# A change to a kernel

A Trainium2 kernel in Tile. Each change is traced through the code before it is run; then its result is given, and at the end why.

## The inputs

From the reference program:

~~~python
kernel_name = 'mk_xattn_ffn_d2_seqx_r4_4ac187'
~~~

The reference program's inputs, by name, type and shape:

~~~text
x: float32 [4, 1024, 256]
ctx_1024: float32 [4, 64, 256]
L0_xattn_conv_w: float32 [4, 256, 256]
L0_xattn_conv_b: float32 [256]
L0_ffn_routing_W: float32 [8, 256]
L0_ffn_expert_bias: float32 [8]
L0_ffn_sW1: float32 [256, 128]
L0_ffn_sb1: float32 [128]
L0_ffn_sW2: float32 [128, 256]
L0_ffn_sb2: float32 [256]
L0_ffn_rW1: float32 [8, 256, 128]
L0_ffn_rb1: float32 [8, 128]
L0_ffn_rW2: float32 [8, 128, 256]
L0_ffn_rb2: float32 [8, 256]
L1_xattn_Wq: float32 [256, 1024]
L1_xattn_bq: float32 [1024]
L1_xattn_Wk: float32 [256, 1024]
L1_xattn_bk: float32 [1024]
L1_xattn_Wv: float32 [256, 1024]
L1_xattn_bv: float32 [1024]
L1_xattn_Wo: float32 [1024, 256]
L1_xattn_bo: float32 [256]
L1_ffn_Wr: float32 [256, 8]
L1_ffn_W1: float32 [8, 256, 384]
L1_ffn_W2: float32 [8, 384, 256]
L1_ffn_W3: float32 [8, 256, 384]
~~~

## The kernel

This version passes the check below. Parts that the changes do not touch are left out, as marked.

~~~python
import math
from contextlib import ExitStack
import concourse.bass as bass
import concourse.tile as tile
from concourse import mybir
from concourse._compat import with_exitstack
from concourse.masks import make_identity
F32 = mybir.dt.float32
I32 = mybir.dt.int32
AF = mybir.ActivationFunctionType
ALU = mybir.AluOpType
AX = mybir.AxisListType
P = 128
B, T, D = 4, 1024, 256
NC = D // P
S = 64
GT = 4
GN = GT * P
E = 8
CONV = 512
RATE = 4
COMP = S // RATE
HEADS, HD = 16, 64
HP = HEADS // 2
HK = HEADS * S
HID = 384
NH = HID // P
EPS = 1e-5
OFF_M, OFF_VO = 0, NC * HK
OFF_W3, OFF_W2, EXPERT = NC * HID, 2 * NC * HID, 2 * NC * HID + NH * D
SLOT = max(OFF_VO + HP * D, 2 * EXPERT)
WHY = "worked out from counts, which cannot leave these bounds"
N = B * T
CAP = N + P
# ... lines 35 to 46 stand in the diff
    tc: tile.TileContext,
    x: bass.AP,
    mem: bass.AP,
    conv_w: bass.AP,
# ... lines 51 to 72 left out
    out: bass.AP,
):
    nc = tc.nc
    const = ctx.enter_context(tc.tile_pool(name="const", bufs=1))
# ... lines 77 to 107 stand in the diff
    def load_group(b, h):
        xs = work0.tile([P, GT, D], F32, tag="xs", name=f"xs_{b}_{h}", bufs=3)
        lo, end = (COMP, CONV) if h == 0 else (CONV + S, T)
        full = (GT - 1) * P
        nc.sync.dma_start(xs[:, : GT - 1, :], x[b, lo : lo + full, :].rearrange("(j p) d -> p j d", p=P))
        nc.sync.dma_start(xs[: end - lo - full, GT - 1, :], x[b, lo + full : end, :])
        if h == 1:
            nc.sync.dma_start(xs[P - S :, GT - 1, :], mem[b])
        nc.sync.dma_start(xres[b][h], rows[b, h])
        xs_tiles[b, h] = xs
# ... lines 118 to 144 stand in the diff
    for e in range(1, E):
        nc.gpsimd.memset(before[:, e, :e], 1.0)
    wr_1 = const.tile([P, NC, E], F32, tag="wr_1", name="wr_1")
# ... lines 148 to 156 stand in the diff
    nc.gpsimd.memset(tri, 1.0)
    nc.gpsimd.affine_select(
        out=tri, in_=tri, compare_op=ALU.is_gt, fill=0.0, base=0, pattern=[[1, P]], channel_multiplier=-1
    )
    cap_c = const.tile([P, GT, E], F32, tag="cap_c", name="cap_c")
# ... lines 162 to 165 left out
    tile_n = const.tile([P, TILES], F32, tag="tile_n", name="tile_n")
    nc.gpsimd.tensor_copy(tile_n, tile_i)
    row_i = const.tile([P, 1], I32, tag="row_i", name="row_i")
    nc.gpsimd.iota(row_i, [[0, 1]], base=0, channel_multiplier=1)
    row_n = const.tile([P, 1], F32, tag="row_n", name="row_n")
    nc.gpsimd.tensor_copy(row_n, row_i)
# ... lines 172 to 178 stand in the diff
        rstd = small.tile([P, GT], F32, tag="rstd", name=f"rstd_{name}", bufs=4)
        n = len(parts)
        if min(parts) < P:
            nc.vector.memset(mv, 0.0)
# ... lines 183 to 191 stand in the diff
        if on_act:
            shift = small.tile([P, GT], F32, tag="shift", name=f"shift_{name}", bufs=4)
            nc.vector.scalar_tensor_tensor(shift[:, :n], mv[:, :n, 0], -1.0, rstd[:, :n], ALU.mult, ALU.mult)
            for j, p in enumerate(parts):
# ... lines 196 to 205 left out
    def transposed(xn, name, pool, tag="xnT"):
        xnT = pool.tile([P, NC, GN], F32, tag=tag, name=f"xnT_{name}")
        for c in range(NC):
            tr = mm_tile(f"tr_{name}_{c}")
            for j in range(GT):
                nc.tensor.transpose(tr[:, j * P : (j + 1) * P], xn[:, j, c * P : (c + 1) * P], ident)
            nc.scalar.copy(xnT[:, c, :], tr)
        return xnT
    def gate_logits(xnT, w, name):
        ps = mm_tile(f"gl_{name}")
        for j in range(GT):
            for c in range(NC):
                nc.tensor.matmul(
                    ps[:, j * E : (j + 1) * E],
                    xnT[:, c, j * P : (j + 1) * P],
                    w[:, c, :],
                    start=(c == 0),
# ... lines 223 to 229 stand in the diff
        aj = a.unsqueeze(2).to_broadcast([P, GT, E, E])
        ae = a.unsqueeze(3).to_broadcast([P, GT, E, E])
        nc.vector.tensor_tensor(gt, aj, ae, ALU.is_gt)
        nc.vector.tensor_tensor(eq, aj, ae, ALU.is_equal)
# ... lines 234 to 240 stand in the diff
    def unordered(inst, group):
# ... lines 242 to 263 stand in the diff
            nc.gpsimd.memset(self.taken[0], 0.0)
            self.last_off = sum(offsets)
            self.off_c = self.keep([1, E], "off_c")
            for e in range(E):
                nc.gpsimd.memset(self.off_c[:, e : e + 1], float((offsets + [0])[e]))
        def zero_spare(self):
# ... lines 270 to 282 stand in the diff
        yield
        cum = small.tile([P, GT, E], F32, tag="cum", name=f"cum_{name}")
        total = layer.keep([P, E], f"taken_{g}_")
        taken = layer.taken[-1]
# ... lines 287 to 293 left out
        ps = o_tile(f"rank_{name}")[:, : GT * E]
# ... lines 295 to 302 left out
        slot = small.tile([P, GT, 2], I32, tag="slot", name=f"slot_{name}", bufs=3)
        nc.vector.tensor_copy(slot, layer.row_of[:, g])
        yield
        for j in range(GT):
            with tc.issue_after(last_rstd[-1].ins):
                for k in range(2):
# ... lines 309 to 408 stand in the diff
        nc.vector.tensor_tensor(z, s, s, ALU.mult)
        nc.vector.tensor_scalar(q, z, 1.0 / 17.0, None, ALU.mult)
# ... lines 411 to 507 stand in the diff
            for c in range(NC):
                nc.tensor.matmul(
                    ps, w[:, c, pr * P : (pr + 1) * P], ctxT[:, c, :], start=(c == 0), stop=(c == NC - 1)
                )
            nc.scalar.activation(dst[:, pr, :], ps, AF.Identity, bias=bT[:, pr : pr + 1])
            yield
# ... lines 514 to 519 stand in the diff
            wq[:, :, : D - 1], wq[:, :, : D - 1], last.to_broadcast([P, HP, D - 1]), ALU.subtract
        )
        nc.vector.tensor_copy(wq[:, :, D - 1 :], biases[:, 0, :].unsqueeze(2))
        slots = big.rearrange("p (b n) -> p b n", b=B)
        for pr in range(0, HP, 2):
            for part in range(NC):
                off = OFF_M + part * HK
                for hh in range(2):
                    at = slice(hh * HD, (hh + 1) * HD)
                    ps = mm_tile(f"m_{pr}_{part}_{hh}")
# ... lines 530 to 534 left out
                    src = ps.rearrange("p (g b s) -> p g b s", g=2, b=B)
                    heads = slots[:, :, off + pr * P : off + (pr + 2) * P]
# ... lines 537 to 548 stand in the diff
                    ps = mm_tile(f"vo_{b}_{pr}_{hh}")
                    for g in range(2):
# ... lines 551 to 564 left out
    def at_prep(pool, b, h):
        name = f"b{b}{h}"
        xg = xres[b][h]
        xn = pool.tile([P, GT, D], F32, tag="xn", name=f"xn_{name}")
        layernorm(xn, xg, [P] * GT, name)
        nc.vector.memset(xn[:, :, D - 1 :], 1.0)
        yield
        ready[1, b, h] = transposed(xn, name, pool)
    def at_scores(pool, b, h, j):
        name = f"{b}{h}{j}"
        xnT = ready[1, b, h]
        L = pool.tile([P, HEADS, S], F32, tag="L", name=f"L_{name}", bufs=5)
        mx = small.tile([P, HEADS], F32, tag="mx", name=f"mx_{name}", bufs=4)
        sm = small.tile([P, HEADS], F32, tag="sm", name=f"sm_{name}", bufs=4)
        for half in range(2):
# ... lines 580 to 608 left out
        for half in range(2):
# ... lines 610 to 616 left out
        xg = xres[b][h]
        po = o_tile(f"ao_{b}{h}{j}")
# ... lines 619 to 627 left out
    def load_experts(n):
        for i in range(2):
            e = 2 * n + i
            def part(lo, k, f):
                at = n * SLOT + i * EXPERT + lo
                return big[:, at : at + k * f].rearrange("p (c f) -> p c f", f=f)
            nc.sync.dma_start(part(0, NC, HID), W1[e].rearrange("(c p) f -> p c f", p=P))
            nc.sync.dma_start(part(OFF_W3, NC, HID), W3[e].rearrange("(c p) f -> p c f", p=P))
            nc.sync.dma_start(part(OFF_W2, NH, D), W2[e].rearrange("(k p) d -> p k d", p=P))
    def l1_route(pool, b, h):
# ... lines 638 to 644 stand in the diff
        xnT = transposed(xn, name, pool, "xnrT")
        yield
        lg = small.tile([P, GT, E], F32, tag="lg", name=f"lg_{name}")
        nc.vector.tensor_copy(lg, gate_logits(xnT, wr_1, name))
        yield
        scatter = route_group(layer1, g, lg, xn, name)
        for _ in range(3):
# ... lines 652 to 663 left out
    def tile_table(layer, pool):
        ps = o_tile("counts")[:, :E]
# ... lines 666 to 669 left out
        behind = layer.behind
# ... lines 671 to 674 left out
        tiles_of = pool.tile([P, E], F32, tag="tiles_of", name="tiles_of")
        more = pool.tile([P, E, N // P], F32, tag="more", name="more")
        starts = tile_n[:, : N // P].unsqueeze(1).to_broadcast([P, E, N // P])
        nc.vector.scalar_tensor_tensor(
            more, starts, float(P), count.unsqueeze(2).to_broadcast([P, E, N // P]), ALU.mult, ALU.is_lt
# ... lines 680 to 706 stand in the diff
            prod[:1], past[:1], layer.off_c.unsqueeze(1).to_broadcast([1, TILES, E]), ALU.mult
# ... lines 708 to 733 stand in the diff
        rows, offs, exs = {}, {}, {}
        def fetch(i):
            if i % step == 0:
# ... lines 737 to 743 stand in the diff
            exs[i] = xt[:, D:]
            tr = mm_tile(f"xtr_{i}")[:, :D]
            for c in range(NC):
                nc.tensor.transpose(tr[:, c * P : (c + 1) * P], xt[:, c * P : (c + 1) * P], ident)
            xT = pool.tile([P, NC, P], F32, tag="xT", name=f"xT_{i}")
            nc.scalar.copy(xT.rearrange("p c t -> p (c t)"), tr)
            return xT
        def up(i, xT):
            ps_h, ps_g = mm_tile(f"h_{i}")[:, :HID], mm_tile(f"g_{i}")[:, :HID]
            for ps, lo in ((ps_h, 0), (ps_g, OFF_W3)):
                for c in range(NC):
                    w = big[:, bass.ds(offs[i] + lo + c * HID, HID)]
                    nc.tensor.matmul(ps, xT[:, c, :], w, start=(c == 0), stop=(c == NC - 1))
            sig = pool.tile([P, HID], F32, tag="usig", name=f"usig_{i}")
            u = pool.tile([P, HID], F32, tag="u", name=f"u_{i}")
            nc.scalar.activation(sig, ps_h, AF.Sigmoid)
            nc.vector.tensor_tensor(u, ps_h, sig, ALU.mult)
            nc.vector.tensor_tensor(u, u, ps_g, ALU.mult)
            return u
        def down(i, u):
            tr = mm_tile(f"utr_{i}")[:, :HID]
            for k in range(NH):
                nc.tensor.transpose(tr[:, k * P : (k + 1) * P], u[:, k * P : (k + 1) * P], ident)
            uT = pool.tile([P, NH, P], F32, tag="uT", name=f"uT_{i}")
            nc.scalar.copy(uT.rearrange("p k t -> p (k t)"), tr)
            return uT
# ... lines 770 to 772 left out
            wt = small.tile([P, 2], F32, tag="wt", name=f"wt_{i}", bufs=3)
# ... lines 774 to 789 left out
        ahead = 3
        xts = {i: fetch(i) for i in range(ahead)}
        xTs = {0: turn(0, xts.pop(0))}
        us, uTs = {}, {}
# ... lines 794 to 804 left out
    ready = {}
    order = [(b, h) for b in range(B) for h in range(2)]
    setup_stack = ctx.enter_context(ExitStack())
    sp = setup_stack.enter_context(tc.tile_pool(name="setup", bufs=1, side="right"))
    def kv_weight(w, name):
        t = spare(B - 1, 0, NC * HK).rearrange("p (c f) -> p c f", c=NC)
        nc.sync.dma_start(t, w.rearrange("(c p) f -> p c f", p=P))
        return t
    def qo_weight(w, name):
        t = sp.tile([P, HP, D], F32, tag="wqo", name=name)
        nc.sync.dma_start(t, w.rearrange("(g p) d -> p g d", p=P))
        return t
    def setup():
        biases = sp.tile([P, 3, HP], F32, tag="biases", name="biases")
        for i, bT in enumerate((bqT, bkT, bvT)):
            nc.sync.dma_start(biases[:, i, :], bT)
        cn = sp.tile([P, 2, D], F32, tag="kvT", name="cn")
        nc.sync.dma_start(cn, mem.rearrange("(k b) s d -> (b s) k d", b=2))
        wk, wq = kv_weight(Wk, "wk"), qo_weight(WqT, "wq")
# ... lines 824 to 839 stand in the diff
    cw = spare(0, 0, RATE * NC * D).rearrange("p (r c o) -> p r c o", r=RATE, c=NC)
    nc.gpsimd.dma_start(cw, conv_w.rearrange("r (c p) o -> p r c o", p=P))
    cb = spare(2, 5 * D, D)[: B * COMP]
    nc.gpsimd.dma_start(cb, conv_b.partition_broadcast(B * COMP))
    comp = spare(2, 4 * D, D)[: B * COMP]
    def compress():
        layernorm(old, old, [P] * 2, "old")
# ... lines 847 to 857 stand in the diff
                po[: B * COMP, :],
                oldT[:, c, :].rearrange("p (i r) -> p i r", r=RATE)[:, :, r],
# ... lines 860 to 862 left out
            )
        yield
# ... lines 865 to 936 stand in the diff
    layer1.zero_spare()
    tp = ctx.enter_context(tc.tile_pool(name="table", bufs=1, side="right"))
    with tc.tile_pool(name="att", bufs=2) as ap:
        tiles = [(b, h, j) for b, h in order for j in range(GT)]
# ... lines 941 to 952 stand in the diff
            if 0 <= g < groups:
                next(gens[g], None)
# ... lines 955 to 961 stand in the diff
                if t >= lag:
                    b, h, j, L, _ = pending.pop(0)
# ... lines 964 to 968 left out
                if t < len(tiles):
                    b1, h1, j1 = tiles[t]
                    pending.append((b1, h1, j1, *at_scores(ap, b1, h1, j1)))
                if 0 < t <= len(tiles):
                    at_normalise(*pending[-2 if t < len(tiles) else -1][3:])
# ... lines 974 to 980 stand in the diff
                    for _ in range(2):
                        go(routes, g - 2)
                elif s == 2:
# ... lines 984 to 991 stand in the diff
            for g in range(groups):
# ... lines 993 to 999 stand in the diff
        nc.sync.dma_start(rows[at], acc[at, :])
def kernel(**inputs):
# ... lines 1002 to 1036 left out
    for name, v in laid.items():
        v = _np.ascontiguousarray(v)
        arrays[f"in_{name}_dram"] = v
        args.append(
            nc.dram_tensor(f"in_{name}_dram", v.shape, mybir.dt.from_np(v.dtype), kind="ExternalInput").ap()
        )
    args.append(nc.dram_tensor("out_0_dram", (B, T, D), F32, kind="ExternalOutput").ap())
# ... lines 1044 to 1047 left out
~~~

## The check

Each version is built for the chip and then run in the instruction-level simulator with its race detector on. The run must end, and the outputs must be finite and agree with the reference within bounds. A version can fail by a data race, a semaphore race, a deadlock, NaN or inf, wrong values, a read of memory that it has not written, or a refusal by the build. The simulator fills memory that was never written with NaN and refuses most reads of bytes that still belong to an earlier tile. Tile gives a tile its slot at its first write; tiles of one tag take their slots in the order in which the code first writes them, while other ready work may be reordered; a deadlock over slots is found when the kernel is built.

## Change 1, to the kernel above

~~~diff
--- before.py
+++ after.py
@@ -35,12 +35,7 @@
 TILES = (2 * N + E * (P - 1)) // P
 SPARE = TILES - 2 * N // P
 ROWS = E * CAP + SPARE * P
-EXTRA = (0, 4)
-def interleave(main, side):
-    for _ in main:
-        next(side, None)
-    for _ in side:
-        pass
+EXTRA = 4
 @with_exitstack
 def kernel_body(
     ctx: ExitStack,
@@ -77,31 +72,25 @@
     xpool = ctx.enter_context(tc.tile_pool(name="xres", bufs=1))
     bigpool = ctx.enter_context(tc.tile_pool(name="big", bufs=1))
     small = ctx.enter_context(tc.tile_pool(name="small", bufs=2))
-    ps_mm = ctx.enter_context(tc.tile_pool(name="ps_mm", bufs=6, space=bass.MemoryType.PSUM))
     ps_o = ctx.enter_context(tc.tile_pool(name="ps_o", bufs=2, space=bass.MemoryType.PSUM))
-    route = ctx.enter_context(tc.tile_pool(name="route", bufs=1))
     w0_stack = ctx.enter_context(ExitStack())
     wpool = w0_stack.enter_context(tc.tile_pool(name="w0", bufs=1))
-    a_stack = w0_stack.enter_context(ExitStack())
-    work0 = a_stack.enter_context(tc.tile_pool(name="work0", bufs=2))
+    work0 = w0_stack.enter_context(tc.tile_pool(name="work0", bufs=2))
+    ps_h, ps_w, ps_mm = (
+        w0_stack.enter_context(tc.tile_pool(name=name, bufs=2, space=bass.MemoryType.PSUM))
+        for name in ("ps_h", "ps_w", "ps_mm0")
+    )
+    mm_pool = [ps_mm]
     big = bigpool.tile([P, B * SLOT], F32, tag="big", name="big")
     def att(b, lo, n, parts=slice(None)):
         at = b * SLOT + lo
         return big[parts, at : at + n]
     def spare(b, lo, n):
         return att(b, OFF_VO + lo, n)
-    class Scratch:
-        def __init__(self, b):
-            self.b, self.at = b, 0
-        def tile(self, shape, dtype, tag, name):
-            dims = dict(zip("abc", shape[1:]))
-            ap = spare(self.b, self.at, math.prod(dims.values()))[: shape[0]]
-            self.at += math.prod(dims.values())
-            return ap.rearrange(f"p ({' '.join(dims)}) -> p {' '.join(dims)}", **dims)
     def mm_tile(name):
-        return ps_mm.tile([P, GN], F32, tag="mm", name=name)
+        return mm_pool[-1].tile([P, GN], F32, tag="mm", name=name)
     def o_tile(name):
-        return ps_o.tile([P, D], F32, tag="o", name=name)
+        return ps_o.tile([P, GN], F32, tag="o", name=name)[:, :D]
     xres = [[xpool.tile([P, GT, D], F32, tag=f"x{b}{h}", name=f"x_{b}_{h}") for h in range(2)] for b in range(B)]
     rows = x.rearrange("b (h j p) d -> b h p j d", h=2, p=P)
     xs_tiles = {}
@@ -118,27 +107,27 @@
     l0_order = [(b, 1) for b in range(B)] + [(b, 0) for b in range(B)]
     for k in range(3):
         load_group(*l0_order[k])
-    w1_0 = wpool.tile([P, E, NC, P], F32, tag="w1_0", name="w1_0")
-    w2_0 = wpool.tile([P, E, D], F32, tag="w2_0", name="w2_0")
-    b2_0 = wpool.tile([P, E, D], F32, tag="b2_0", name="b2_0")
-    sw1 = work0.tile([P, NC, P], F32, tag="sw1", name="sw1", bufs=1)
-    sw2 = work0.tile([P, D], F32, tag="sw2", name="sw2", bufs=1)
-    sb2_r = work0.tile([1, D], F32, tag="sb2_r", name="sb2_r", bufs=1)
-    b1_c = work0.tile([P, E + 1], F32, tag="b1_c", name="b1_c", bufs=1)
-    sb1_c = b1_c[:, E:]
-    rw_0 = work0.tile([P, NC, E], F32, tag="rw_0", name="rw_0", bufs=1)
-    eb_0 = work0.tile([P, E], F32, tag="eb_0", name="eb_0", bufs=1)
+    w1_0 = wpool.tile([P, E + 1, NC, P], F32, tag="w1_0", name="w1_0")
+    w2_0 = wpool.tile([P, E + 1, D], F32, tag="w2_0", name="w2_0")
+    b2_0 = wpool.tile([E + 1, D], F32, tag="b2_0", name="b2_0")
+    b1_0 = wpool.tile([P, E + 1], F32, tag="b1_0", name="b1_0")
+    rw_0 = wpool.tile([P, NC, E], F32, tag="rw_0", name="rw_0")
+    eb_0 = wpool.tile([P, E], F32, tag="eb_0", name="eb_0")
     nc.scalar.dma_start(rw_0, routing_wT.rearrange("(c p) e -> p c e", p=P))
     nc.scalar.dma_start(eb_0, expert_bias.partition_broadcast(P))
-    nc.scalar.dma_start(b1_c, b1T)
-    nc.scalar.dma_start(sw1, sW1.rearrange("(c p) f -> p c f", p=P))
-    nc.scalar.dma_start(sw2, sW2)
-    nc.scalar.dma_start(sb2_r, sb2.unsqueeze(0))
+    nc.scalar.dma_start(b1_0, b1T)
+    nc.scalar.dma_start(w1_0[:, E], sW1.rearrange("(c p) f -> p c f", p=P))
+    for c in range(NC):
+        nc.scalar.dma_start(w1_0[:, :E, c, :], rW1[:, c * P : (c + 1) * P, :].rearrange("e p f -> p e f"))
+    nc.scalar.dma_start(w2_0[:, E], sW2)
+    nc.scalar.dma_start(w2_0[:, :E], rW2.rearrange("e p d -> p e d"))
+    nc.scalar.dma_start(b2_0[:E], rb2)
+    nc.scalar.dma_start(b2_0[E:], sb2.unsqueeze(0))
     ident = const.tile([P, P], F32, tag="ident", name="ident")
     make_identity(nc, ident)
     neg_half = const.tile([P, GT], F32, tag="neg_half", name="neg_half")
     nc.gpsimd.memset(neg_half, -0.5)
-    half_c = const.tile([P, 2 * B * GT * 2], F32, tag="half_c", name="half_c")
+    half_c = const.tile([P, GT, E], F32, tag="half_c", name="half_c")
     nc.gpsimd.memset(half_c, 0.5)
     before = const.tile([P, E, E], F32, tag="before", name="before")
     nc.gpsimd.memset(before, 0.0)
@@ -148,9 +137,18 @@
     nc.scalar.dma_start(wr_1, Wr.rearrange("(c p) e -> p c e", p=P))
     bo_bc = const.tile([P, D], F32, tag="bo_bc", name="bo_bc")
     nc.scalar.dma_start(bo_bc, bo.partition_broadcast(P))
-    zeros_c = const.tile([P, D // 8], F32, tag="zeros", name="zeros")
-    nc.gpsimd.memset(zeros_c, 0.0)
-    zeros = zeros_c.unsqueeze(1).to_broadcast([P, 8, D // 8])
+    pick = const.tile([E + 1, E, P], F32, tag="pick", name="pick")
+    nc.gpsimd.memset(pick, 1.0)
+    for base, step in ((0, 1), (0, -1)):
+        nc.gpsimd.affine_select(
+            out=pick,
+            in_=pick,
+            compare_op=ALU.is_ge,
+            fill=0.0,
+            base=base,
+            pattern=[[-step, E], [0, P]],
+            channel_multiplier=step,
+        )
     ones = const.tile([P, P], F32, tag="ones", name="ones")
     nc.gpsimd.memset(ones, 1.0)
     tri = const.tile([P, P], F32, tag="tri", name="tri")
@@ -172,7 +170,7 @@
     token_i = const.tile([P, 2 * B, GT], I32, tag="token_i", name="token_i")
     nc.gpsimd.iota(token_i.rearrange("p g j -> p (g j)"), [[P, 2 * B * GT]], base=0, channel_multiplier=1)
     last_rstd = []
-    def ln_begin(src, parts, name):
+    def ln_stats(src, parts, name):
         stats = small.tile([P, GT, 6], F32, tag="stats", name=f"stats_{name}")
         mv = small.tile([P, GT, 2], F32, tag="mv", name=f"mv_{name}", bufs=4)
         ve = small.tile([P, GT], F32, tag="ve", name=f"ve_{name}", bufs=4)
@@ -183,9 +181,13 @@
         for j, p in enumerate(parts):
             nc.vector.bn_stats(stats[:p, j, :], src[:p, j, :])
             nc.vector.bn_aggr(mv[:p, j, :], stats[:p, j, :])
+            if j == 1:
+                yield
         nc.vector.tensor_scalar_add(ve[:, :n], mv[:, :n, 1], EPS)
         last_rstd.append(nc.gpsimd.tensor_tensor(rstd[:, :n], ve[:, :n], neg_half[:, :n], ALU.pow))
-        return mv, rstd
+        yield mv, rstd
+    def ln_begin(src, parts, name):
+        return [state for state in ln_stats(src, parts, name)][-1]
     def ln_end(dst, src, parts, name, state, on_act=False):
         mv, rstd = state
         n = len(parts)
@@ -223,7 +225,7 @@
                     stop=(c == NC - 1),
                 )
         return ps[:, : GT * E].rearrange("p (j e) -> p j e", e=E)
-    def top2(a, name, each):
+    def top2(a, name, each=None):
         gt = small.tile([P, GT, E, E], F32, tag="gt", name=f"gt_{name}", bufs=1)
         eq = small.tile([P, GT, E, E], F32, tag="eq", name=f"eq_{name}", bufs=1)
         sel = small.tile([P, GT, E], F32, tag="sel", name=f"sel_{name}")
@@ -234,7 +236,7 @@
         nc.vector.tensor_tensor(eq, eq, before.unsqueeze(1).to_broadcast([P, GT, E, E]), ALU.mult)
         nc.vector.tensor_tensor(gt, gt, eq, ALU.add)
         nc.vector.tensor_reduce(sel, gt, AX.X, ALU.add)
-        for k in range(2):
+        for k in range(2 if each is not None else 0):
             nc.vector.tensor_scalar(each[:, :, k, :], sel, float(k), None, ALU.is_equal)
         nc.vector.tensor_scalar(sel, sel, 2.0, None, ALU.is_lt)
         return sel
@@ -242,22 +244,16 @@
         tc.declare_no_dep(inst.ins, group=group, reason="disjoint rows")
         tc.add_to_no_dep_group(group, inst.ins)
     class Layer:
-        def __init__(self, n, offsets, pool):
-            self.n, self.pool = n, pool
-            self.extra = EXTRA[n]
-            self.xsorted = tc.dram_tile([ROWS, D + self.extra], F32, name=f"xsorted{n}")
-            if self.extra:
-                self.pos = self.keep([P, TILES], "pos")
-                self.pads = self.keep([P, self.extra], "pads")
-                nc.gpsimd.memset(self.pads, 0.0)
-            else:
-                self.ysorted = tc.dram_tile([TILES * P, D], F32, name=f"ysorted{n}")
-                self.yrow = self.keep([P, 2 * B, GT, 2], "yrow", I32)
+        def __init__(self, offsets, pool):
+            self.pool = pool
+            self.xsorted = tc.dram_tile([ROWS, D + EXTRA], F32, name="xsorted")
+            self.pos = self.keep([P, TILES], "pos")
+            self.zero = self.keep([P, D + EXTRA], "zero")
+            nc.gpsimd.memset(self.zero, 0.0)
+            self.pads = self.zero[:, D:]
             self.choice = self.keep([P, 2 * B, GT, 2, E], "choice")
             self.row_of = self.keep([P, 2 * B, GT, 2], "row_of")
             self.logit = self.keep([P, 2 * B, GT, 2], "logit")
-            if n == 0:
-                self.weight = self.keep([P, 2 * B, GT, 2], "weight")
             self.first, self.offset = self.keep([1, TILES], "first", I32), self.keep([1, TILES], "offset", I32)
             self.behind = self.keep([1, E], "behind", I32)
             self.taken = [self.keep([P, E], "taken")]
@@ -270,13 +266,10 @@
             for k in range(SPARE):
                 self.zero_rows(E * CAP + k * P)
         def keep(self, shape, name, dtype=F32):
-            return self.pool.tile(shape, dtype, tag=f"{name}{self.n}", name=f"{name}{self.n}")
+            return self.pool.tile(shape, dtype, tag=name, name=name)
         def zero_rows(self, at):
             rows = self.xsorted[at : at + P, :] if isinstance(at, int) else self.xsorted[bass.ds(at, P), :]
-            dma = nc.sync.dma_start(rows[:, :D].rearrange("p (k d) -> p k d", k=8), zeros)
-            unordered(dma, f"scatter{self.n}")
-            if self.extra:
-                unordered(nc.sync.dma_start(rows[:, D:], self.pads), f"scatter{self.n}")
+            unordered(nc.sync.dma_start(rows, self.zero), "scatter")
     def route_group(layer, g, lg, xn, name):
         each = layer.choice[:, g]
         sel = top2(lg, name, each)
@@ -309,100 +302,49 @@
                     dma = nc.gpsimd.indirect_dma_start(
                         out=layer.xsorted,
                         out_offset=bass.IndirectOffsetOnAxis(ap=slot[:, j, k : k + 1], axis=0),
-                        in_=xn[:, j, : D + layer.extra],
+                        in_=xn[:, j, :],
                         in_offset=None,
                     )
-                    unordered(dma, f"scatter{layer.n}")
+                    unordered(dma, "scatter")
             yield
-    def combine(layer, g, j, pool):
-        xg = xres[g // 2][g % 2]
-        for k in range(2):
-            y = pool.tile([P, D], F32, tag="yk", name=f"yk{layer.n}_{g}{j}{k}", bufs=6)
-            with tc.issue_after(last_rstd[-1].ins):
-                nc.gpsimd.indirect_dma_start(
-                    out=y,
-                    out_offset=None,
-                    in_=layer.ysorted,
-                    in_offset=bass.IndirectOffsetOnAxis(ap=layer.yrow[:, g, j, k : k + 1], axis=0),
-                )
-            nc.vector.scalar_tensor_tensor(
-                xg[:, j, :], y, layer.weight[:, g, j, k : k + 1], xg[:, j, :], ALU.mult, ALU.add
-            )
-    layer0 = Layer(0, [NC * P] * (E - 1), route)
-    def expert_weights():
-        lastrow = spare(1, 0, E * P).rearrange("p (e f) -> p e f", e=E)
-        nc.sync.dma_start(lastrow, rW1[:, D - 1, :].partition_broadcast(P))
-        for c in range(NC):
-            nc.sync.dma_start(w1_0[:, :, c, :], rW1[:, c * P : (c + 1) * P, :].rearrange("e p f -> p e f"))
-        tr = o_tile("b1r")[:E, :P]
-        nc.tensor.transpose(tr, b1_c[:, :E], ident)
-        b1r = spare(1, E * P, P)[:E]
-        nc.scalar.copy(b1r, tr)
-        yield
-        nc.sync.dma_start(w2_0, rW2.rearrange("e p d -> p e d"))
-        nc.sync.dma_start(b2_0, rb2.partition_broadcast(P))
-        with tc.issue_after(last_rstd[-1].ins):
-            for c in range(NC):
-                nc.gpsimd.tensor_tensor(w1_0[:, :, c, :], w1_0[:, :, c, :], lastrow, ALU.subtract)
-            nc.gpsimd.dma_start(w1_0[P - 1 :, :, NC - 1, :], b1r)
     def l0_memory(i):
         b, h = l0_order[i]
         xs = xs_tiles[b, h]
         parts = [P] * (GT - 1) + [P - COMP if h == 0 else P - S]
-        state = ln_begin(xs, parts, f"m{i}")
+        stats = ln_stats(xs, parts, f"m{i}")
+        next(stats)
+        yield
+        state = next(stats)
         yield
         ln_end(xs, xs, parts, f"m{i}", state, on_act=True)
-    def l0_norm(i):
+        yield
+    def l0_prep(i):
         b, h = l0_order[i]
         xg, xs = xres[b][h], xs_tiles.pop((b, h))
         nc.vector.tensor_tensor(xg, xg, xs, ALU.add)
-        xn = work0.tile([P, GT, D], F32, tag="xn", name=f"xn_a{i}", bufs=3)
-        state = ln_begin(xg, [P] * GT, f"a{i}")
+        yield
+        xn = work0.tile([P, GT, D], F32, tag="xn", name=f"xn_a{i}")
+        stats = ln_stats(xg, [P] * GT, f"a{i}")
+        next(stats)
+        yield
+        state = next(stats)
         yield
         ln_end(xn, xg, [P] * GT, f"a{i}", state, on_act=True)
-        ready[0, i] = (xn, transposed(xn, f"a{i}", work0))
-    def l0_logits(i):
-        xn, xnT = ready.pop((0, i))
+        yield
+        xnT = transposed(xn, f"a{i}", work0)
+        ready[0, i] = [xnT]
+        yield
         gl = gate_logits(xnT, rw_0, f"a{i}")
-        nc.gpsimd.memset(xn[:, :, D - 1 :], 1.0)
-        ps = mm_tile(f"h_a{i}")
-        for c in range(NC):
-            nc.tensor.matmul(ps, sw1[:, c, :], xnT[:, c, :], start=(c == 0), stop=(c == NC - 1))
-        sig = work0.tile([P, GN], F32, tag="sig", name=f"sig_a{i}")
-        nc.scalar.activation(sig, ps, AF.Sigmoid, bias=sb1_c)
-        ready[0, i] = (xn, gl, ps, sig)
-    def l0_route(i):
-        b, h = l0_order[i]
-        xn, gl, ps, sig = ready.pop((0, i))
+        yield
         lg = small.tile([P, GT, E], F32, tag="lg", name=f"lg_a{i}")
         nc.vector.tensor_tensor(lg, gl, eb_0.unsqueeze(1).to_broadcast([P, GT, E]), ALU.add)
-        hT = work0.tile([P, GN], F32, tag="hT", name=f"hT_a{i}")
-        nc.vector.scalar_tensor_tensor(hT, ps, sb1_c, sig, ALU.add, ALU.mult)
-        ready[0, i] = hT
-        yield
-        yield from route_group(layer0, 2 * b + h, lg, xn, f"a{i}")
-    def l0_shared(i):
-        b, h = l0_order[i]
-        xg, hT = xres[b][h], ready.pop((0, i))
-        sums = []
-        for j in range(0, GT, 2):
-            po = mm_tile(f"y_a{i}_{j}")
-            for k in range(2):
-                cols = slice((j + k) * P, (j + k + 1) * P)
-                y = po[:, k * D : (k + 1) * D]
-                nc.tensor.matmul(y, hT[:, cols], sw2, start=True, stop=False)
-                nc.tensor.matmul(y, ones[:1, :], sb2_r, start=False, stop=True)
-            sums.append((po, xg[:, j : j + 2, :].rearrange("p j d -> p (j d)")))
-        for po, both in sums:
-            yield
-            nc.vector.tensor_tensor(both, po, both, ALU.add)
-    def l0_weights():
-        n = 2 * B * GT * 2
-        lg = layer0.logit.rearrange("p g j k -> p (g j k)")
-        w = layer0.weight.rearrange("p g j k -> p (g j k)")
-        na, g, s, z, q = (small.tile([P, n], F32, tag=t, name=f"{t}_w", bufs=1) for t in ("na", "g", "s", "z", "q"))
+        na, g, s, z, q, act = (
+            small.tile([P, GT, E], F32, tag=t, name=f"{t}_a{i}", bufs=1) for t in ("na", "g", "s", "z", "q", "act")
+        )
         nc.vector.scalar_tensor_tensor(na, lg, -1.0, lg, ALU.mult, ALU.min)
         nc.scalar.activation(g, na, AF.Sigmoid)
+        sel = top2(lg, f"a{i}")
+        yield
         nc.vector.tensor_scalar(s, g, -1.0, 2.0, ALU.mult, ALU.add)
         nc.vector.reciprocal(s, s)
         nc.vector.tensor_tensor(s, s, g, ALU.mult)
@@ -411,97 +353,76 @@
         for k in range(15, 1, -2):
             nc.vector.scalar_tensor_tensor(q, q, 1.0 / k, z, ALU.add, ALU.mult)
         nc.vector.scalar_tensor_tensor(q, q, 1.0, s, ALU.add, ALU.mult)
-        nc.vector.tensor_scalar(na, lg, 0.0, None, ALU.max)
-        nc.vector.scalar_tensor_tensor(q, q, 2.0, na, ALU.mult, ALU.add)
-        nc.gpsimd.tensor_tensor(w, q, half_c, ALU.pow)
+        nc.vector.tensor_scalar(lg, lg, 0.0, None, ALU.max)
+        nc.vector.scalar_tensor_tensor(q, q, 2.0, lg, ALU.mult, ALU.add)
+        nc.gpsimd.tensor_tensor(act, q, half_c, ALU.pow)
+        yield
+        cf = small.tile([P, GT, E + 1], F32, tag="cf", name=f"cf_a{i}")
+        nc.gpsimd.memset(cf[:, :, E:], 1.0)
+        nc.vector.tensor_tensor(cf[:, :, :E], act, sel, ALU.mult)
+        yield
+        tr = mm_tile(f"cft_a{i}")
+        for j in range(GT):
+            nc.tensor.transpose(tr[: E + 1, j * P : (j + 1) * P], cf[:, j, :], ident)
+        cfT = work0.tile([E + 1, GN], F32, tag="cfT", name=f"cfT_a{i}")
+        nc.scalar.copy(cfT, tr[: E + 1, :])
+        ready[0, i].append(cfT)
+        yield
+    l0_experts = [E, *range(E)]
+    ups, hids, sums = {}, {}, {}
+    def l0_up(n):
+        i, e = n // (E + 1), l0_experts[n % (E + 1)]
+        xnT, bias = ready[0, i][0], b1_0[:, e : e + 1]
+        ps = ps_h.tile([P, GN], F32, tag="h", name=f"h_a{i}_{e}")
+        for c in range(NC):
+            nc.tensor.matmul(ps, w1_0[:, e, c, :], xnT[:, c, :], start=(c == 0), stop=(c == NC - 1))
+        sig = work0.tile([P, GN], F32, tag="sig", name=f"sig_a{i}_{e}", bufs=3)
+        nc.scalar.activation(sig, ps, AF.Sigmoid, bias=bias)
+        ups[n] = (ps, sig)
+    def l0_weigh(n):
+        i, e = n // (E + 1), l0_experts[n % (E + 1)]
+        ps, sig = ups.pop(n)
+        hT = work0.tile([P, GN], F32, tag="hT", name=f"hT_a{i}_{e}", bufs=4)
+        nc.vector.scalar_tensor_tensor(hT, ps, b1_0[:, e : e + 1], sig, ALU.add, ALU.mult)
+        if e < E:
+            wt = ps_w.tile([P, GN], F32, tag="wt", name=f"wt_a{i}_{e}")
+            nc.tensor.matmul(wt, pick[:, e, :], ready[0, i][1], start=True, stop=True)
+            nc.vector.tensor_tensor(hT, hT, wt, ALU.mult)
+        hids[n] = hT
+    def l0_down(n):
+        i, e = n // (E + 1), l0_experts[n % (E + 1)]
+        hT = hids.pop(n)
+        if n % (E + 1) == 0:
+            sums[i] = [ps_o.tile([P, GN], F32, tag="o", name=f"y_a{i}_{k}") for k in range(2)]
+        for j in range(GT):
+            nc.tensor.matmul(
+                sums[i][j // 2][:, (j % 2) * D : (j % 2 + 1) * D],
+                hT[:, j * P : (j + 1) * P],
+                w2_0[:, e, :],
+                start=(n % (E + 1) == 0 and j % 2 == 0),
+                stop=False,
+            )
+        if n % (E + 1) == E:
+            b, h = l0_order[i]
+            cfT = ready.pop((0, i))[1]
+            for j in range(GT):
+                po = sums[i][j // 2]
+                nc.tensor.matmul(
+                    po[:, (j % 2) * D : (j % 2 + 1) * D],
+                    cfT[:, j * P : (j + 1) * P],
+                    b2_0,
+                    start=False,
+                    stop=True,
+                )
+            for k, po in enumerate(sums.pop(i)):
+                both = xres[b][h][:, 2 * k : 2 * k + 2, :].rearrange("p j d -> p (j d)")
+                nc.vector.tensor_tensor(both, po, both, ALU.add)
+    PE, SP = mybir.EngineType.PE, mybir.EngineType.SP
     def load_values(tab, i, n, top, engines):
         _, vals = nc.values_load_multi_w_load_instructions(
             tab[:, i : i + n], engines=engines, min_val=0, max_val=top, skip_runtime_bounds_check_because=WHY
         )
         return {i + k: v for k, v in enumerate(vals)}
-    PE, DVE, SP = mybir.EngineType.PE, mybir.EngineType.DVE, mybir.EngineType.SP
-    def l0_tiles(pool, table):
-        first, offset = table
-        step = 8
-        rows, offs = {}, {}
-        w1 = w1_0.rearrange("p e c f -> p (e c f)")
-        w2 = w2_0.rearrange("p e d -> p (e d)")
-        b2 = b2_0.rearrange("p e d -> p (e d)")
-        pairs = [range(i, min(i + 2, TILES)) for i in range(0, TILES, 2)]
-        def fetch(q):
-            i = pairs[q][0]
-            if i % step == 0:
-                n = min(step, TILES - i)
-                rows.update(load_values(first, i, n, ROWS - P, [SP]))
-                offs.update(load_values(offset, i, n, layer0.last_off, [PE, DVE]))
-            xt = pool.tile([P, 2, D], F32, tag="xt", name=f"xt0_{q}", bufs=5)
-            for k, i in enumerate(pairs[q]):
-                nc.sync.dma_start(xt[:, k, :], layer0.xsorted[bass.ds(rows[i], P), :])
-            return xt
-        def turn(q, xt):
-            n = len(pairs[q])
-            tr = mm_tile(f"xtr0_{q}")
-            for k in range(n):
-                for c in range(NC):
-                    at = (k * NC + c) * P
-                    nc.tensor.transpose(tr[:, at : at + P], xt[:, k, c * P : (c + 1) * P], ident)
-            xT = pool.tile([P, 2, NC, P], F32, tag="xT", name=f"xT0_{q}", bufs=3)
-            nc.scalar.copy(xT[:, :n].rearrange("p k c t -> p (k c t)"), tr[:, : n * D])
-            return xT
-        def up(q, xT):
-            n = len(pairs[q])
-            ps = o_tile(f"h0_{q}")[:, : n * P]
-            for k, i in enumerate(pairs[q]):
-                for c in range(NC):
-                    w = w1[:, bass.ds(offs[i] + c * P, P)]
-                    nc.tensor.matmul(
-                        ps[:, k * P : (k + 1) * P], xT[:, k, c, :], w, start=(c == 0), stop=(c == NC - 1)
-                    )
-            sig = pool.tile([P, 2 * P], F32, tag="usig", name=f"usig0_{q}")
-            u = pool.tile([P, 2 * P], F32, tag="u", name=f"u0_{q}")
-            nc.scalar.activation(sig[:, : n * P], ps, AF.Sigmoid)
-            nc.vector.tensor_tensor(u[:, : n * P], ps, sig[:, : n * P], ALU.mult)
-            return u
-        def down(q, u):
-            n = len(pairs[q])
-            tr = o_tile(f"utr0_{q}")[:, : n * P]
-            for k in range(n):
-                nc.tensor.transpose(tr[:, k * P : (k + 1) * P], u[:, k * P : (k + 1) * P], ident)
-            uT = pool.tile([P, 2 * P], F32, tag="uT", name=f"uT0_{q}")
-            nc.scalar.copy(uT[:, : n * P], tr)
-            return uT
-        def out_(q, uT):
-            n = len(pairs[q])
-            po = mm_tile(f"yo0_{q}")
-            y = pool.tile([P, 2, D], F32, tag="y", name=f"y0_{q}", bufs=3)
-            for k, i in enumerate(pairs[q]):
-                nc.tensor.matmul(
-                    po[:, k * D : (k + 1) * D],
-                    uT[:, k * P : (k + 1) * P],
-                    w2[:, bass.ds(offs[i], D)],
-                    start=True,
-                    stop=True,
-                )
-            for k, i in enumerate(pairs[q]):
-                nc.vector.tensor_tensor(y[:, k, :], po[:, k * D : (k + 1) * D], b2[:, bass.ds(offs[i], D)], ALU.add)
-            at = pairs[q][0] * P
-            dst = layer0.ysorted[at : at + n * P, :].rearrange("(k p) d -> p k d", p=P)
-            nc.sync.dma_start(dst, y[:, :n, :])
-        ahead, last = 4, len(pairs)
-        xts = {q: fetch(q) for q in range(ahead)}
-        xTs = {q: turn(q, xts.pop(q)) for q in range(2)}
-        uTs = {}
-        for q in range(last + 1):
-            if q + ahead < last:
-                xts[q + ahead] = fetch(q + ahead)
-            if q < last:
-                u = up(q, xTs.pop(q))
-            if q > 0:
-                out_(q - 1, uTs.pop(q - 1))
-            if q + 2 < last:
-                xTs[q + 2] = turn(q + 2, xts.pop(q + 2))
-            if q < last:
-                uTs[q] = down(q, u)
     def project(ctxT, w, bT, dst, name):
         for pr in range(HP):
             ps = mm_tile(f"{name}_{pr}")[:, :D]
@@ -514,6 +435,7 @@
     def setup_keys(pool, ctxT, wk, wq, biases):
         kT = pool.tile([P, HP, B * S], F32, tag="kvT", name="kT")
         yield from project(ctxT, wk, biases[:, 1, :], kT, "k")
+        wv = kv_weight(Wv, "wv")
         last = pool.tile([P, HP, 1], F32, tag="last", name="last")
         nc.vector.tensor_copy(last, wq[:, :, D - 1 :])
         nc.vector.tensor_tensor(
@@ -537,12 +459,11 @@
                     dst = heads.rearrange("p b (g h s) -> p g h b s", g=2, h=2)[:, :, hh]
                     nc.scalar.mul(dst, src, HD**-0.5)
                 yield
+        return wv
     def setup_values(pool, ctxT, wv, wo, biases):
         vT = pool.tile([P, HP, B * S], F32, tag="kvT", name="vT")
         yield from project(ctxT, wv, biases[:, 2, :], vT, "v")
         for b in range(B):
-            if b == 0:
-                yield "v"
             for pr in range(0, HP, 2):
                 for hh in range(2):
                     at = slice(hh * HD, (hh + 1) * HD)
@@ -638,7 +559,7 @@
         name = f"c{b}{h}"
         xg = xres[b][h]
         g = 2 * b + h
-        xn = pool.tile([P, GT, D + layer1.extra], F32, tag="xnr", name=f"xnr_{name}")
+        xn = pool.tile([P, GT, D + EXTRA], F32, tag="xnr", name=f"xnr_{name}")
         layernorm(xn[:, :, :D], xg, [P] * GT, name)
         nc.sync.dma_start(acc[g * GN : (g + 1) * GN, :].rearrange("(j p) d -> p j d", p=P), xg)
         yield
@@ -680,27 +601,23 @@
         )
         nc.vector.tensor_reduce(tiles_of, more, AX.X, ALU.add)
         begins = pool.tile([P, E], F32, tag="begins", name="begins")
-        parts = P if layer.extra else 1
-        ends = pool.tile([parts, E], F32, tag="ends", name="ends")
-        upto = pool.tile([P, E, E], F32, tag="upto", name="upto")
-        nc.vector.tensor_tensor(upto, before, tiles_of.unsqueeze(1).to_broadcast([P, E, E]), ALU.mult)
-        nc.vector.tensor_reduce(begins, upto, AX.X, ALU.add)
-        nc.vector.tensor_tensor(ends, begins[:parts], tiles_of[:parts], ALU.add)
-        past = pool.tile([parts, TILES, E], F32, tag="past", name="past")
+        ends = pool.tile([P, E], F32, tag="ends", name="ends")
+        nc.vector.tensor_tensor(ends, begins, tiles_of, ALU.add)
+        past = pool.tile([P, TILES, E], F32, tag="past", name="past")
         nc.vector.tensor_tensor(
             past,
-            ends.unsqueeze(1).to_broadcast([parts, TILES, E]),
-            tile_n[:parts].unsqueeze(2).to_broadcast([parts, TILES, E]),
+            ends.unsqueeze(1).to_broadcast([P, TILES, E]),
+            tile_n.unsqueeze(2).to_broadcast([P, TILES, E]),
             ALU.is_le,
         )
-        skip = pool.tile([parts, E], F32, tag="skip", name="skip")
-        nc.vector.tensor_scalar(skip, tiles_of[:parts], -float(P), float(CAP), ALU.mult, ALU.add)
-        prod = pool.tile([parts, TILES, E], F32, tag="prod", name="prod")
-        tab = pool.tile([parts, TILES], F32, tag="tab", name="tab")
+        skip = pool.tile([P, E], F32, tag="skip", name="skip")
+        nc.vector.tensor_scalar(skip, tiles_of, -float(P), float(CAP), ALU.mult, ALU.add)
+        prod = pool.tile([P, TILES, E], F32, tag="prod", name="prod")
+        tab = pool.tile([P, TILES], F32, tag="tab", name="tab")
         first, offset = layer.first, layer.offset
-        nc.vector.tensor_tensor(prod, past, skip.unsqueeze(1).to_broadcast([parts, TILES, E]), ALU.mult)
+        nc.vector.tensor_tensor(prod, past, skip.unsqueeze(1).to_broadcast([P, TILES, E]), ALU.mult)
         nc.vector.tensor_reduce(tab, prod, AX.X, ALU.add)
-        nc.vector.scalar_tensor_tensor(tab, tile_n[:parts], float(P), tab, ALU.mult, ALU.add)
+        nc.vector.scalar_tensor_tensor(tab, tile_n, float(P), tab, ALU.mult, ALU.add)
         nc.vector.tensor_copy(first, tab[:1])
         off = pool.tile([1, TILES], F32, tag="off", name="off")
         nc.vector.tensor_tensor(
@@ -708,26 +625,8 @@
         )
         nc.vector.tensor_reduce(off, prod[:1], AX.X, ALU.add)
         nc.vector.tensor_copy(offset, off)
-        if layer.extra:
-            nc.vector.tensor_scalar(layer.pos, tab, row_n, None, ALU.add)
-        yield first, offset
-        if layer.extra:
-            return
-        shift = pool.tile([P, E], F32, tag="shift", name="shift")
-        nc.vector.scalar_tensor_tensor(shift, begins, float(P), cap_c[:, 0, :], ALU.mult, ALU.subtract)
-        k = 2 * B * GT * 2
-        moved = pool.tile([P, k, E], F32, tag="moved", name="moved")
-        at = pool.tile([P, k], F32, tag="at", name="at")
-        nc.vector.tensor_tensor(
-            moved,
-            layer.choice.rearrange("p g j k e -> p (g j k) e"),
-            shift.unsqueeze(1).to_broadcast([P, k, E]),
-            ALU.mult,
-        )
-        nc.vector.tensor_reduce(at, moved, AX.X, ALU.add)
-        nc.vector.tensor_tensor(
-            layer.yrow.rearrange("p g j k -> p (g j k)"), at, layer.row_of.rearrange("p g j k -> p (g j k)"), ALU.add
-        )
+        nc.vector.tensor_scalar(layer.pos, tab, row_n, None, ALU.add)
+        return first, offset
     def l1_tiles(pool, table):
         first, offset = table
         step = 8
@@ -737,7 +636,7 @@
                 n = min(step, TILES - i)
                 rows.update(load_values(first, i, n, ROWS - P, [SP]))
                 offs.update(load_values(offset, i, n, layer1.last_off, [PE]))
-            xt = pool.tile([P, D + layer1.extra], F32, tag="xt", name=f"xt_{i}", bufs=8)
+            xt = pool.tile([P, D + EXTRA], F32, tag="xt", name=f"xt_{i}", bufs=8)
             nc.sync.dma_start(xt, layer1.xsorted[bass.ds(rows[i], P), :])
             return xt
         def turn(i, xt):
@@ -824,16 +723,15 @@
         yield
         ctxT = sp.tile([P, NC, B * S], F32, tag="ctxT", name="ctxT")
         for c in range(NC):
-            tr = o_tile(f"ctxt_{c}")
+            tr = mm_tile(f"ctxt_{c}")[:, : 2 * P]
             for k in range(2):
                 nc.tensor.transpose(tr[:, k * P : (k + 1) * P], cn[:, k, c * P : (c + 1) * P], ident)
             nc.scalar.copy(ctxT[:, c, :], tr)
         yield
-        yield from setup_keys(sp, ctxT, wk, wq, biases)
-        wv, wo = kv_weight(Wv, "wv"), qo_weight(Wo, "wo")
-        yield
+        wv = yield from setup_keys(sp, ctxT, wk, wq, biases)
+        wo = qo_weight(Wo, "wo")
         yield from setup_values(sp, ctxT, wv, wo, biases)
-    also, held = setup(), []
+    also = setup()
     old = spare(2, 0, 2 * D).rearrange("p (k d) -> p k d", k=2)
     for b in range(B):
         nc.gpsimd.dma_start(old[(b % 2) * S : (b % 2 + 1) * S, b // 2, :], x[b, CONV : CONV + S, :])
@@ -847,11 +745,12 @@
         yield
         oldT = spare(2, 2 * D, 2 * D).rearrange("p (c t) -> p c t", c=NC)
         for c in range(NC):
-            tr = o_tile(f"oldt_{c}")
+            tr = mm_tile(f"oldt_{c}")[:, : 2 * P]
             for k in range(2):
                 nc.tensor.transpose(tr[:, k * P : (k + 1) * P], old[:, k, c * P : (c + 1) * P], ident)
             nc.scalar.copy(oldT[:, c, :], tr)
-        po = o_tile("comp_ps")
+        yield
+        po = mm_tile("comp_ps")[:, :D]
         steps = [(c, r) for c in range(NC) for r in range(RATE)]
         for c, r in steps:
             nc.tensor.matmul(
@@ -865,72 +764,47 @@
         nc.vector.tensor_tensor(comp, po[: B * COMP, :], cb, ALU.add)
     def step(gen):
         return next(gen, None)
-    def fill(n):
-        for _ in range(n):
-            if not held:
-                held.extend(k for k in [next(also)] if k)
-    conv, experts = compress(), expert_weights()
-    groups = len(l0_order)
+    conv = compress()
+    groups, per = len(l0_order), E + 1
+    first, last = -16, groups * per
+    plan = {}
+    def at(n, gen):
+        plan.setdefault(n, []).append(gen)
+    for i in range(groups):
+        memory, prep = l0_memory(i), l0_prep(i)
+        for k in range(3):
+            at(i * per - 16 + k, memory)
+        for k in (0, 1, 2, 3, 5, 6, 7, 8, 10, 11):
+            at(i * per - 11 + k, prep)
+    for k in range(4):
+        at(8 + 2 * k, conv)
+    step(also)
     with tc.manual_schedule(engines={mybir.EngineType.DVE, mybir.EngineType.PE}):
-        mem0, mem1, norm0 = l0_memory(0), l0_memory(1), l0_norm(0)
-        for gen in (mem0, mem1, mem0, norm0, mem1, norm0, conv):
-            step(gen)
-        l0_logits(0)
-        for i in range(groups):
-            norm = l0_norm(i + 1) if i + 1 < groups else iter(())
-            memory = l0_memory(i + 2) if i + 2 < groups else iter(())
-            route_i = l0_route(i)
-            if i == 1:
-                step(conv)
-            step(norm)
-            if i + 3 < groups:
-                b, h = l0_order[i + 3]
-                load_group(b, h)
-                if h == 0:
-                    nc.sync.dma_start(xs_tiles[b, h][P - COMP :, GT - 1, :], comp[b * COMP : (b + 1) * COMP, :])
-            fill(1 if i == 0 else 2)
-            step(route_i)
-            shared = l0_shared(i)
-            step(shared)
-            step(route_i)
-            fill(0 if i == 0 else 2)
-            step(norm)
-            step(memory)
-            step(route_i)
-            step(shared)
-            if i + 1 < groups:
-                l0_logits(i + 1)
-            if 0 < i < 3:
-                step(experts)
-            if i == 3:
-                layer0.zero_spare()
-            if i == 0:
-                step(conv)
-            step(route_i)
-            step(memory)
-            step(shared)
-            if i > 0:
-                for _ in behind:
-                    pass
-            behind = route_i
-        for _ in behind:
-            pass
-        while not held:
-            fill(1)
-    a_stack.close()
-    with tc.tile_pool(name="tiles0", bufs=2) as lp:
-        table = tile_table(layer0, Scratch(0))
-        ends = next(table)
-        for _ in table:
-            pass
-        l0_tiles(lp, ends)
+        for n in range(first, last + 2):
+            i, k = divmod(n, per)
+            if 0 <= n < last:
+                l0_up(n)
+            if 0 < n <= last:
+                l0_weigh(n - 1)
+            if n > 1:
+                l0_down(n - 2)
+            for gen in plan.get(n, ()):
+                step(gen)
+            if k == 8 and 3 <= i + 5 < groups:
+                load_group(*l0_order[i + 5])
+            if k == 0 and B <= i + 2 < groups:
+                b, h = l0_order[i + 2]
+                nc.sync.dma_start(xs_tiles[b, h][P - COMP :, GT - 1, :], comp[b * COMP : (b + 1) * COMP, :])
+            if n > 3 and k % 3 < 2:
+                step(also)
         for _ in also:
             pass
-        l0_weights()
     w0_stack.close()
     setup_stack.close()
+    ps_mm = ctx.enter_context(tc.tile_pool(name="ps_mm", bufs=6, space=bass.MemoryType.PSUM))
+    mm_pool.append(ps_mm)
     route1 = ctx.enter_context(tc.tile_pool(name="route1", bufs=1))
-    layer1 = Layer(1, [EXPERT + (SLOT - 2 * EXPERT if e % 2 else 0) for e in range(E - 1)], route1)
+    layer1 = Layer([EXPERT + (SLOT - 2 * EXPERT if e % 2 else 0) for e in range(E - 1)], route1)
     acc = tc.dram_tile([N + P, D], F32, name="acc")
     nc.gpsimd.iota(layer1.pads[:, :1].bitcast(I32), [[0, 1]], base=N, channel_multiplier=1)
     nc.gpsimd.memset(layer1.pads[:, 1:2], -1.0)
@@ -941,12 +815,7 @@
         groups = len(order)
         lag = 2
         def feed(g):
-            b, h = order[g]
-            for half in range(2):
-                for j in range(2):
-                    combine(layer0, 2 * b + h, 2 * half + j, ap)
-                yield
-            yield from at_prep(ap, b, h)
+            yield from at_prep(ap, *order[g])
         feeds = [feed(g) for g in range(groups)]
         routes = [l1_route(ap, b, h) for b, h in order]
         def go(gens, g):
@@ -955,7 +824,6 @@
         with tc.manual_schedule(engines={mybir.EngineType.PE, mybir.EngineType.Activation}):
             for _ in feeds[0]:
                 pass
-            go(feeds, 1)
             pending = []
             for t in range(len(tiles) + lag):
                 g, s = divmod(t, GT)
@@ -974,7 +842,6 @@
                 if t >= lag:
                     at_out(b, h, j, pT)
                 if s == 0:
-                    go(feeds, g + 1)
                     go(routes, g - 2)
                 elif s == 1:
                     go(feeds, g + 1)
@@ -984,8 +851,6 @@
                     go(routes, g - 1)
                     for _ in range(2):
                         go(routes, g - 2)
-                else:
-                    go(feeds, g + 2)
                 if s == 2 and g % 2 == 0 and 0 < g < groups:
                     load_experts(g // 2 - 1)
             load_experts(B - 1)
@@ -993,7 +858,7 @@
                 for _ in routes[g]:
                     pass
     with tc.tile_pool(name="l1", bufs=2) as lp:
-        l1_tiles(lp, next(tile_table(layer1, tp)))
+        l1_tiles(lp, tile_table(layer1, tp))
     rows = out.rearrange("b t d -> (b t) d")
     for g in range(2 * B):
         at = slice(g * GN, (g + 1) * GN)
~~~

### Trace

1. The hunks in order.
- `EXTRA = 4` replaces a tuple, and `interleave` goes.
- Pools: `route` goes. `ps_h`, `ps_w` and `ps_mm0` (2 bufs each) join `ps_o`, and `ps_mm` (6) opens later.
- Weights: `w1_0`, `w2_0`, `b1_0` and `b2_0` hold E+1 experts; `zeros_c` is replaced by `pick`.
- `ln_stats` becomes a generator, and `each` becomes optional in `top2`.
- `Layer` loses its index and gains `zero`, with `pads` a view of it.
- Layer 0 turns from sorted tiles into dense experts: `l0_prep`, `l0_up`, `l0_weigh`, `l0_down`.
- `wv` is loaded inside `setup_keys`; the setup transposes use `mm_tile`.
- `tile_table` loses `parts`, `upto`, the reduce into `begins`, and `yrow`; it returns instead of yielding.
- A new `plan` loop drives everything, and the feeds lose `combine`.

2. PSUM space. Each [P, 512] F32 tile takes 2048 bytes, one bank. During layer 0 the count is 2+2+2+2 = 8 of 8 banks. After `w0_stack.close()`, `ps_o` 2 and `ps_mm` 6 again make 8. This fits. `mm_pool.append(ps_mm)` comes after the close, so later `mm_tile` calls use the new pool.

3. Accumulation in `l0_down`. Two groups share a bank: columns 0–255 (j even) and 256–511 (j odd). `start=(n % (E + 1) == 0 and j % 2 == 0)` sets the first flag only for j = 0 and j = 2, one per bank. Does j = 1 then add onto stale data? The Trainium skill's PSUM page says the flag clears the written-bits over the whole 2 KiB bank on the quadrants written, and that a matmul without it overwrites where the bit is clear. So j = 1 overwrites on its first pass and adds for the other experts. The columns are disjoint, which is the idiom that page allows. Closed.

4. `pick`. The first select keeps p - e >= 0 and the second keeps e - p >= 0, so ones remain only at p = e. Row 8 is zero for every e in 0..7. `pick[:, e, :]` (K=9, M=128) against `cfT` [9, 512] spreads row e over 128 partitions. In `nc.vector.tensor_tensor(hT, hT, wt, ALU.mult)` only `wt` is in PSUM; the first operation takes only `ps` from there. Both are legal for VectorE.

5. First trips of the plan. For i = 0, `l0_memory` steps at n = -16, -15, -14. `l0_prep` steps at -11, -10, -9, -8, -6, -5, -4, -3, -1, 0. Its fifth step (n = -6) sets `ready[0, 0] = [xnT]`; its tenth (n = 0) appends `cfT`. `l0_up(0)` at n = 0 needs only `xnT`. `l0_weigh(0)` at n = 1 is the shared expert. `l0_weigh(1)` at n = 2 is the first to use `ready[0, i][1]`. In order.

6. Middle and end. Group i+2 allocates `xnT` at 9i+12, while group i last reads its own in `l0_up` at 9i+8; two buffers suffice. `ready.pop((0, i))` comes in `l0_down(9i+8)` at n = 9i+10, after the last `l0_weigh` at 9i+9. The loop ends at n = 73 with `l0_down(71)`. No index is missing.

7. `xs`, 3 buffers. `load_group` for index 3 comes at n = -10 (i = -2, k = 8), after index 0 was last read at n = -11. In general index i+5 loads at 9i+8 and index i+2 is last read at 9i+7. The `comp` DMA for index i+2 is at n = 9i, before its memory step at 9i+2. `conv` runs at 8, 10, 12, 14, before the first such DMA at n = 18. Closed.

8. Can the setup overwrite `comp` in `spare(2, ...)` before its last DMA at n = 45? `step(also)` is called once before the loop, then at k = 0, 1, 3, 4, 6, 7 for n > 3. Context takes 1 of these calls, keys 8, the M products 8 and values 8, so the first VO step is call 26, at n = 42. That is batch 0. Batch 2 comes at n = 45 at the earliest, even with one yield per batch, and the `comp` DMA is written before `step(also)` in that iteration. The write therefore follows the read in code order. Closed.

9. `mm` with 2 buffers: can `gate_logits` hold a slot too long? `gl` is read by DVE one prep step later. Meanwhile PE needs the other slot for the setup products, which ScalarE empties. One slot remains free to cycle, so no closed wait appears.

10. `Layer` padding. `self.pads = self.zero[:, D:]` is filled by the iota and memsets before `layer1.zero_spare()`. `zero_rows` sends all 260 columns, matching `xsorted` width `D + EXTRA`. Fine.

11. `tile_table`. Who writes each operand? `tiles_of` is written by `nc.vector.tensor_reduce(tiles_of, more, AX.X, ALU.add)`. Then come `begins = pool.tile([P, E], F32, tag="begins", name="begins")`, `ends = pool.tile(...)` and `nc.vector.tensor_tensor(ends, begins, tiles_of, ALU.add)`. The old writer of `begins` was `nc.vector.tensor_reduce(begins, upto, AX.X, ALU.add)`, removed together with the product of `before` and `tiles_of`. Does any other line write it? The hunk is printed whole from the allocation to the `return`; the left-out lines of the function come before the allocation. The tag `begins` has no other tile. So `begins` is never written.

12. Consequence. `l1_tiles(lp, tile_table(layer1, tp))` calls this on the only path to the output. The DVE add reads 128×8 floats that nothing wrote. `ends` feeds `past`, then `tab`, `first` and `offset`, which become DMA row addresses and weight offsets. The read itself is the first bad event; NaN or bad indices would only follow from it.

13. The feeds. `at_prep` needs two advances per group; `go(feeds, g + 1)` at s == 1 gives one, and the rest depends on left-out lines, as it did before. No verdict rests on this.

14. Weighing. The dense layer 0, its banks and its schedule hold in every trip checked. The unwritten `begins` is certain on every schedule and precedes any use of its values. Forecast: the check fails with a read of memory that was never written, at the add into `ends`. Reports of NaN or a build refusal are less likely forms of the same fault.

Verdict before the run: it reads memory that it has not written, or goes out of bounds (chance of passing: 3 in 100).

### Result

The version deadlocked.

~~~text
DeadlockException: Deadlock detected!
Tile wo_1305 (needed by I-1306, InstDMACopy from kernel.py::714) is waiting for a slot of tag 'wqo' of pool 'setup' (bufs=1); all of that tag's slots are held by wq_191.
Tile xs_2_0_877 (needed by I-878, InstDMACopy from kernel.py::101) is waiting for a slot of tag 'xs' of pool 'work0' (bufs=3); all of that tag's slots are held by xs_0_0_334, xs_1_0_590, xs_3_1_226.
Tile cf_a4_1445 (needed by I-1446, InstMemset from kernel.py::361) is waiting for a slot of tag 'cf' of pool 'small' (bufs=2); all of that tag's slots are held by cf_a2_865, cf_a3_1164.
Tile k_5_760 (needed by I-761, InstMatmult from kernel.py::430) is waiting for a slot of tag 'mm' of pool 'ps_mm0' (bufs=2); all of that tag's slots are held by comp_ps_718, gl_a2_745.
If the tiles on a line above must be live at the same time, raise bufs= for their tag or give some of them another tag.
  line 909, in kernel: with tile.TileContext(nc) as tc:
~~~

## Trying a fix

The last waiting line has `k_5` without a slot of `mm` (bufs=2), held by `comp_ps` and `gl_a2`. `comp_ps` is written at n = 12 but read by the DVE add at n = 14. `gl_a2` is written at n = 13 and read at n = 14. The setup call at n = 13 is `k_5`. PE runs in code order, so the n = 14 `wt` matmul waits behind `k_5`; DVE needs that `wt` in `l0_weigh(13)` before it reaches either reader. The two-buffer pool with this plan closes the cycle. The `wo`, `xs` and `cf` lines wait behind it. One holder must be released before `k_5`; joining the `comp` add to its matmuls needs no bank. Separately, step 11 holds: `begins` lost its writer, so that is restored.

~~~diff
--- before.py
+++ after.py
@@ -602,4 +602,7 @@
         nc.vector.tensor_reduce(tiles_of, more, AX.X, ALU.add)
         begins = pool.tile([P, E], F32, tag="begins", name="begins")
+        upto = pool.tile([P, E, E], F32, tag="upto", name="upto")
+        nc.vector.tensor_tensor(upto, before, tiles_of.unsqueeze(1).to_broadcast([P, E, E]), ALU.mult)
+        nc.vector.tensor_reduce(begins, upto, AX.X, ALU.add)
         ends = pool.tile([P, E], F32, tag="ends", name="ends")
         nc.vector.tensor_tensor(ends, begins, tiles_of, ALU.add)
@@ -761,5 +764,4 @@
                 stop=(c, r) == steps[-1],
             )
-        yield
         nc.vector.tensor_tensor(comp, po[: B * COMP, :], cb, ALU.add)
     def step(gen):
~~~

The DVE add now stands at n = 12, ahead of every later `wt` dependence, so `comp_ps` is free for `k_5` while `gl_a2` holds the other slot. The fourth `conv` step becomes empty, which `next(gen, None)` permits. `begins` again counts tiles of earlier experts; `upto` adds 256 bytes per partition. The left-out VO copy, if it held two `mm` tiles while logits are pending, could stall again; that and a fault in the untried dense layer are the remaining risks. Chance of passing: 78 in 100.

The patched version stopped with an error in the simulator.

~~~text
RuntimeError: I-637: start=False matmul into y_a0_0_379 outside an open accumulation group in that PSUM bank (none started, already stopped, or the data belongs to another group): missing start=True?
~~~

### A second try, on top of the first

The build passes, so the first deadlock is gone; a fault that it hid now shows. The message names `y_a0_0`, the bank that `l0_down` fills for j = 0 and j = 1 of group 0, and calls a `start=False` matmul outside an open group. Only j = 0 carries the start, and it opens one group for the bank. Passes 0 to 8 use `stop=False`. In the final loop over `b2_0` at n = 10, j = 0 carries `stop=True` and closes the bank's group; j = 1 then accumulates into a closed one. I-637 lies between I-379, the tile's number at n = 2, and `comp_ps_718` at n = 12 in the first message, which suits n = 10. The change wrote that stop. Only the bank's last matmul may stop, so the flag must follow j, mirroring the start.

~~~diff
--- before.py
+++ after.py
@@ -413,5 +413,5 @@
                     b2_0,
                     start=False,
-                    stop=True,
+                    stop=(j % 2 == 1),
                 )
             for k, po in enumerate(sums.pop(i)):
~~~

Each bank now has one start, at j = 0 or 2 of the first pass, and one stop, at j = 1 or 3 of the bias pass, with every accumulation between them. The DVE add reads the whole bank after both stops. The flag moves no data and takes no space. What remains is a fault later in the run: dense-layer values, the shared `big` regions, or the table behind the restored `begins`, none of which has run to its end. Chance of passing: 84 in 100.

The patched version passed the check.

The patched version passed the check and was not run on a chip. The run bears out the three edits together; no run tested the restored `begins` writer alone. The stop edit cures the fault for the check only; on trn2 the flag has no observable effect.

## Why change 1 failed

The rule for the deadlock: under `tc.manual_schedule` with DVE and PE in `engines=`, as here, DVE and PE follow code order, so a slot whose reader on one of them comes later in the code cannot be freed early. A PE tile in between that needs the slot closes a cycle when DVE, before it reaches that reader, waits for PE work that stands behind that tile. Before the change `comp_ps` and the setup transposes took `o` tiles, and `mm` had six buffers. The waits for `wqo`, `xs` and `cf` are likely consequences.

The second fault has its own rule, which the simulator's message points to: here, where every matmul into the bank writes all 128 partitions, one accumulation group is open per PSUM bank, and a stop closes it, whatever columns the stopping matmul wrote. Before the change each column group in `l0_shared` opened and closed itself in turn, with `start=True, stop=False` and then `start=False, stop=True`. The Trainium skill's PSUM page says that setting the last flag has no observable effect on hardware.

On a chip. The build stops while the instructions are being ordered, so no program exists and nothing reaches a chip.

The trace in hindsight. Step 9 went wrong. It saw one long-lived holder, `gl`, and concluded "One slot remains free to cycle". It left out `po = mm_tile("comp_ps")[:, :D]`, which the change moved from the `o` tag into `mm`. Step 7 had already written "`conv` runs at 8, 10, 12, 14", step 5 the spacing of the prep steps and step 8 the setup calls. Joined, they showed two slots against three tiles before the run.

Step 3 checked the start flags and the written-bits, then wrote "Closed" without following `stop=True` over the j loop that adds `b2_0`, where two column groups share a bank.

Step 11's fault is real in the printed code: `begins` had no writer. Its outcome was never run, because the patched version restored the writer in the first try. Steps 12 and 14 treated it as the first event met, but the slot cycle, found at build, came first. Step 14's claim that the dense layer 0 holds falls with steps 3 and 9.

To carry over. When a change moves a tile into a tag, or cuts the buffers of a tag, under a manual schedule, list per iteration every tile of that tag still awaiting its reader, across all interleaved generators, and check whether that reader sits behind an instruction of the blocked engine. Where column groups share a PSUM bank under one start, follow the stop as well: it belongs on the bank's last matmul.
